# A change to a kernel

A Trainium2 kernel in raw Bass. Each change is traced through the code before it is run; then its result is given, and at the end why.

## The inputs

From the reference program:

~~~python
kernel_name = 'mk_adaln_d1_jaxref_r8_0e0a1a'
~~~

The reference program's inputs, by name, type and shape:

~~~text
L0_attn_hidden_states: float32 [32, 256, 128]
L0_attn_w_q: float32 [32, 128]
L0_attn_w_k: float32 [32, 128]
L0_attn_w_v: float32 [32, 128]
L0_attn_w_o: float32 [128, 32]
L0_attn_gate: float32 [1]
L0_attn_memory: float32 [32, 32]
L0_attn_memory_norm: float32 [32]
L0_ffn_w_gate: float32 [8, 128]
L0_ffn_W1: float32 [8, 128, 512]
L0_ffn_b1: float32 [8, 512]
L0_ffn_W2: float32 [8, 512, 128]
L0_ffn_b2: float32 [8, 128]
L0_c: float32 [32, 128]
L0_wmod: float32 [128, 768]
~~~

## The kernel

This version passes the check below. Parts that the changes do not touch are left out, as marked.

~~~python
import concourse.bass as bass
from concourse import mybir
from contextlib import ExitStack
import numpy as np
def build_adaln_block(nc, A):
    f32, f16 = mybir.dt.float32, mybir.dt.float16
    i32, u32 = mybir.dt.int32, mybir.dt.uint32
    ALU, ACT, AX = mybir.AluOpType, mybir.ActivationFunctionType, mybir.AxisListType
    ds = bass.ds
    BATCH, SEQ, D = 32, 256, 128
    DM = 32
    E, FF = 8, 512
    TOK = 128
    TILES = BATCH * SEQ // TOK
    PAIRS = BATCH // 2
    PT = 4
    W = D + 1
    LN_EPS, CLIP = 1e-5, 1e-6
    GPAIRS = (7, 5, 4)
    GROUPS = len(GPAIRS)
    PAIRS_TO = [sum(GPAIRS[:g + 1]) for g in range(GROUPS)]
    GT = tuple(n * PT for n in GPAIRS)
    G0 = tuple(PT * n - m for n, m in zip(PAIRS_TO, GT))
    GTM = max(GT)
    SLOT, SH = 2 * TOK, 2
    RING = 4
    ST = tuple(2 * TOK * n // SLOT + E - 1 for n in GT)
    S0 = tuple(sum(ST[:g]) for g in range(GROUPS + 1))
    SLOTS = S0[-1]
    LAG = 6
    BODY = 2 * RING
    TURNS = SLOTS // BODY
    JT = 2 * TOK * GTM // 2 // SLOT
    CH = 4
    CHUNKS = TILES // CH
    YRING = 8
    LN1 = (0, 2 * PT, 6 * PT, TILES)
    NORMS = [0] + [n // PT for n in LN1[1:-1]]
    EARLY = 2
    LOOPED = 4
    ZS = 8
    ZERO0 = tuple(sum(-(-s // ZS) for s in ST[:g]) for g in range(GROUPS + 1))
    MIX0 = S0[1] // BODY + 2
    MIXED = TURNS - MIX0
    KB = FF // 128
    ctx = ExitStack()
    with ctx:
        def sb(name, shape, dt):
            return ctx.enter_context(nc.sbuf_tensor(name, shape, dt))
        def pb(name, shape, dt):
            return ctx.enter_context(nc.psum_tensor(name, shape, dt))
        def sem(name):
            return ctx.enter_context(nc.semaphore(name))
        X = sb("X", [128, TILES * D], f32)
        GA = sb("GA", [128, BATCH * D], f32)
        ROW = sb("ROW", [128, TILES * 2 * D], f16)
# ... lines 57 to 69 left out
        mn2 = sb("mn2", [4 * DM, 1], f32)
        gate = sb("gate", [128, 1], f32)
        gate_terms = sb("gate_terms", [128, 8], f32)
        wvo = sb("wvo", [128, D], f32)
        memo = sb("memo", [4 * DM, D], f32)
        MEMO = sb("MEMO", [4 * DM, PAIRS, W], f32)
        MR = sb("MR", [4 * DM, 2, W], f32)
        wgT = sb("wgT", [128, E], f32)
        stats1 = sb("stats1", [128, TILES * 6], f32)
        mean1 = sb("mean1", [128, TILES], f32)
        rstd1 = sb("rstd1", [128, TILES], f32)
        shift1 = sb("shift1", [128, TILES], f32)
        ln1_scratch = sb("ln1_scratch", [128, 6 * TILES], f32)
        bound = sb("bound", [128, 8], f32)
        bound_all = sb("bound_all", [128, 8], f32)
        x_scales = sb("x_scales", [128, 12], f32)
        ATT = sb("ATT", [128, 8 * PT * D], f32)
        def attention(n, m=1):
            return ATT[:, n * PT * D:(n + m) * PT * D]
        XN, HT = (attention(n, 2).rearrange("p (b c) -> p b c", b=2) for n in (0, 2))
        T1, XN2, H2T = (attention(n) for n in (4, 6, 7))
        RL = sb("RL", [128, SEQ], f32)
        EX = sb("EX", [128, SEQ], f32)
        SIG = sb("SIG", [128, 2, SEQ], f32)
        KT = sb("KT", [128, 2, SEQ], f32)
        VP = sb("VP", [128, 2, PT, W], f32)
        AM = sb("AM", [128, 2, 3 * TOK], f32)
        DN = sb("DN", [128, 8], f32)
        RC = sb("RC", [128, 8], f32)
        stats2 = sb("stats2", [128, PT * 6], f32)
        meanvar2 = sb("meanvar2", [128, PT, 2], f32)
        rstd2 = sb("rstd2", [128, 3, PT], f32)
        HH = sb("HH", [128, PT * TOK], f16)
        HL = sb("HL", [128, PT * TOK], f16)
        identh = sb("identh", [128, 128], f16)
        wgh = sb("wgh", [128, 2 * E], f16)
        tiny = sb("tiny", [128, 1], f32)
        RT = sb("RT", [128, 12, GTM * E], f32)
        RS = sb("RS", [128, 12, GTM], f32)
        RC16 = sb("RC16", [128, GTM * E], f16)
        CW = sb("CW", [128, 2, TILES], f32)
        POS = sb("POS", [128, 2 * TILES], u32)
        EXPT = sb("EXPT", [128, SLOTS], i32)
        slot_ends = sb("slot_ends", [128, 3, E], f32)
        CMP = sb("CMP", [128, max(ST) * E], f32)
        iotaf = sb("iotaf", [128, 512], f32)
        iota_e = sb("iota_e", [128, GTM * E], f32)
        iota_j = sb("iota_j", [128, E * JT], f32)
        iota_s = sb("iota_s", [128, max(ST) * E], f32)
        notfirst = sb("notfirst", [128, E * TILES], f32)
        upper = sb("upper", [128, 128], f16)
        onesh = sb("onesh", [128, 128], f16)
        WST = sb("WST", [128, 2, E * FF], f32)
        W1S, W2S = (WST[:, n, :].bitcast(f16) for n in range(2))
        WT = sb("WT", [128, 2 * FF], f32)
        WP = WT[:].bitcast(f16).rearrange("p (i c) -> p i c", i=2)
        WCHUNKS = WST[:].rearrange("p n c -> p (n c)")
        YG = ROW[:].bitcast(f32)
        b1T = sb("b1T", [128, E * KB], f32)
        b2B = sb("b2B", [128, E * D], f32)
        w_parts = sb("w_parts", [128, 4], f32)
        w_bound = sb("w_bound", [128, 4], f32)
        w_bound_all = sb("w_bound_all", [128, 4], f32)
        f_scales = sb("f_scales", [128, 20], f32)
        zero = sb("zero", [128, 2 * D], f16)
        flag = sb("flag", [1, CHUNKS], f32)
        XT = WT[:].bitcast(f16).rearrange("p (r c) -> p r c", r=4)
        G = attention(0, 4).rearrange("p (r c) -> p r c", r=2)
        GH, GL = (attention(n, 2).bitcast(f16).rearrange("p (r c) -> p r c", r=2) for n in (4, 6))
        YR = VP[:].rearrange("p a b c -> p (a b c)")[:, 0:RING * SH * D].rearrange("p (r c) -> p r c", r=RING)
        psX = pb("psX", [128, 512], f32)
        psQK = pb("psQK", [128, 512], f32)
        psV = pb("psV", [128, 512], f32)
        psA = pb("psA", [128, 2048], f32)
        psS, psP = psA[:, 0:1024], psA[:, 1024:2048]
        psH = pb("psH", [128, 512], f32)
        psU = [[psA[:, 0:512], psA[:, 512:1024]], [psV[:], psH[:]]]
        psD = [psP[:, 0:512], psP[:, 512:1024]]
        xg = [nc.dram_tensor(f"slot_rows{g}", [ST[g] * SLOT, 2 * D], f16).ap() for g in range(GROUPS)]
        yg = [nc.dram_tensor(f"slot_out{g}", [ST[g] * SLOT, D], f32).ap() for g in range(GROUPS)]
        gsc = nc.dram_tensor("gate_rows", [BATCH, 2 * D], f32).ap()
        c_in, small_in, wmod_in, w_in = sem("c_in"), sem("small_in"), sem("wmod_in"), sem("w_in")
        x_in = [sem(f"x_in{n}") for n in range(8)]
        gr_out, ga_in, gb_in = sem("gr_out"), sem("ga_in"), sem("gb_in")
        ones_ready, const_ready, iota_done, route_const = sem("ones_ready"), sem("const_ready"), sem("iota_done"), sem("route_const")
        tiny_ready = sem("tiny_ready")
        zero_ready, zeroed = sem("zero_ready"), [sem(f"zeroed{g}") for g in range(GROUPS)]
        setup_link = sem("setup_link")
        c_exp, g_exp, silu_ready = sem("c_exp"), sem("g_exp"), sem("silu_ready")
        mod_mm, prep_mm, ga_mm, memo_ready, fold_ready = (sem("mod_mm"), sem("prep_mm"), sem("ga_mm"), sem("memo_ready"),
                                                            sem("fold_ready"))
        mod_ready, gr_ready, w_ready = sem("mod_ready"), sem("gr_ready"), sem("w_ready")
        ln1_var, ln1_ln, ln1_exp, ln1_ready = sem("ln1_var"), sem("ln1_ln"), sem("ln1_exp"), sem("ln1_ready")
        mr_in = [sem(f"mr_in{j}") for j in range(2)]
        bnd_ready, bnd_all, wb_ready, wb_all = sem("bnd_ready"), sem("bnd_all"), sem("wb_ready"), sem("wb_all")
        ws_ready, ws_high, ws_low, ws_moved = sem("ws_ready"), sem("ws_high"), sem("ws_low"), [sem(f"ws_moved{i}") for i in range(2)]
        xn_ready, xn_turned, hT_ready = sem("xn_ready"), sem("xn_turned"), sem("hT_ready")
        qk_done, rl_link, er_ready, sig_ready, kt_ready = (sem("qk_done"), sem("rl_link"), sem("er_ready"),
                                                           sem("sig_ready"), sem("kt_ready"))
        v_done, vp_ready, sc_done, av_done = sem("v_done"), sem("vp_ready"), sem("sc_done"), sem("av_done")
        am_ready, am_side, mem_done = sem("am_ready"), sem("am_side"), sem("mem_done")
        rc_link, rc_ready, t1_ready, t2_ready = sem("rc_link"), sem("rc_ready"), sem("t1_ready"), sem("t2_ready")
        var_ready, ln2_ln, ln2_exp, newton_link = (sem("var_ready"), sem("ln2_ln"),
                                                               sem("ln2_exp"), sem("newton_link"))
        xn2_ready, xn2_turned, h2t_ready = sem("xn2_ready"), sem("xn2_turned"), sem("h2t_ready")
        hi_ready, lo_ready, lg_done = sem("hi_ready"), sem("lo_ready"), sem("lg_done")
        parts_turned, row_ready = sem("parts_turned"), sem("row_ready")
        route_step, z_ready, ez_ready, choice_ready = sem("route_step"), sem("z_ready"), sem("ez_ready"), sem("choice_ready")
        rank_done, rbase_link, pos_ready = sem("rank_done"), sem("rbase_link"), sem("pos_ready")
        scattered = [sem(f"scattered{g}") for g in range(GROUPS)]
        xt_in = [sem(f"xt_in{k}") for k in range(RING)]
        y_out = [sem(f"y_out{k}") for k in range(RING)]
        up_done, g_ready = sem("up_done"), sem("g_ready")
        ghigh_ready, glow_ready, down_done, y_ready = sem("ghigh_ready"), sem("glow_ready"), sem("down_done"), sem("y_ready")
        gathered, scaled = [sem(f"gathered{n}") for n in range(2)], sem("scaled")
        half_in = [sem(f"half_in{h}") for h in range(2)]
        rows_in, mix_link, mixed, out_done = sem("rows_in"), sem("mix_link"), sem("mixed"), sem("out_done")
        block = ctx.enter_context(nc.Block())
        def ge(eng, s, v):
            if isinstance(v, int) and v <= 0:
                return
            eng.wait_ge(s, v)
        def links(eng, s, base):
            n = [0]
            def link(ins):
                n[0] += 1
                ins.then_inc(s, 1)
                eng.wait_ge(s, base + n[0])
            return link
        def steps(eng, step, route, after={}, weights=False, last=lambda: None, beside={}):
            for p in range(-1, 5):
                step(p, p % 2, p // 2, 0, **({"beside": beside[p]} if p in beside else {}))
                after.get(p, lambda: None)()
            for g, (first, end) in enumerate(((2, 4), (4, 6))):
                with eng.Fori(first, end) as n:
                    for k in range(2):
                        step(2 * n + 1 + k, 1 - k, n + k, g, **({"weights": (g, 2 * n - 4 + k)} if weights else {}))
                if g == 0:
                    route(g)
            for p in range(PAIRS - 3, PAIRS + 2):
                step(p, p % 2, p // 2, bisect(PAIRS_TO, p - 2))
                if p == PAIRS_TO[1] + 1:
                    route(1)
            last()
            route(GROUPS - 1)
        def ffn_loop(eng, stages, mix=None):
            offsets = [d for d, _, needs in stages if needs]
            held = [eng.alloc_register(f"expert{k}") for k in range(BODY)]
            free = max(2, -min(offsets))
            def fetch(n, lo):
                count = RING
                if isinstance(n, int):
                    count = min(count, SLOTS - BODY * n - lo)
                if count > 0:
                    eng.load(held[lo:lo + count], EXPT[0:1, ds(BODY * n + lo, count)])
            def turn(n, steps=BODY, mix=None):
                static = isinstance(n, int)
                for k in range(steps):
                    if k == free:
                        fetch(n, RING)
                    if k == RING + free:
                        fetch(n + 1, 0)
                    for d, run, needs in stages:
                        t, m = BODY * n + k + d, (k + d) // RING
                        if not static or 0 <= t < SLOTS:
                            run(t, (k + d) % RING, 2 * n + m,
                                eng.snap(held[(k + d) % BODY], min_val=0, max_val=E - 1) if needs else None)
                    if mix and k % 2:
                        mix(n - MIX0, n - MIX0, k // 2)
            fetch(0, 0)
            turn(0)
            if mix:
                with eng.Fori(1, MIX0) as n:
                    turn(n)
                with eng.Fori(MIX0, TURNS) as n:
                    turn(n, mix=mix)
            else:
                with eng.Fori(1, TURNS) as n:
                    turn(n)
            turn(TURNS, SLOTS - TURNS * BODY - min(d for d, _, _ in stages))
        def bisect(bounds, x):
            return sum(b <= x for b in bounds)
        def stored(k, slots):
            return len(range(k, slots, RING))
        def has(p):
            return not isinstance(p, int) or 0 <= p < PAIRS
        def product(kind, b, t, lo=0):
            o = (2 * kind + b) * 512 + t * W
            return psA[:, o + lo:o + W]
        LOCAL, MEMORY = 0, 1
        @block.sync
        def _(sp):
            sp.dma_start(cT[:], A["cT"]).then_inc(c_in, 16)
            sp.dma_start(wmod[:], A["wmod"]).then_inc(wmod_in, 16)
            xt = A["x"].rearrange("(t p) d -> p t d", p=128)
            Xv = X[:].rearrange("p (t d) -> p t d", d=D)
            sp.dma_start(Xv[:, 0:8, :], xt[:, 0:8, :]).then_inc(x_in[0], 16)
            for t, name in ((wqk, "wqkT"), (wv, "wv"), (woT, "woT"), (memT, "memT2"), (mn2, "mnorm2"), (gate, "gate"),
                            (wgT, "wgT")):
                sp.dma_start(t[:], A[name]).then_inc(small_in, 16)
            for n in range(1, 8):
                sp.dma_start(Xv[:, 8 * n:8 * n + 8, :], xt[:, 8 * n:8 * n + 8, :]).then_inc(x_in[n], 16)
            sp.wait_ge(gr_ready, 1)
            sp.dma_start(gsc, gate_pair[:, 0:2 * D]).then_inc(gr_out, 16)
            sp.wait_ge(gr_out, 16)
            sp.dma_start(GA[:, 2 * EARLY * D:].rearrange("p (b d) -> p b d", d=D),
                         gsc[2 * EARLY:, 0:D].rearrange("(o b) d -> o b d", o=1).broadcast_to([128, BATCH - 2 * EARLY, D])
                         ).then_inc(ga_in, 16)
            for n, name in enumerate(("W1", "W2")):
                sp.dma_start(WST[:, n, :].rearrange("p (k c) -> p k c", c=512), A[name].rearrange("p (k c) -> p k c", c=512)
                             ).then_inc(w_in, 16)
            sp.dma_start(b1T[:], A["b1T"]).then_inc(w_in, 16)
            sp.dma_start(b2B[:], A["b2"].rearrange("(o e) d -> o (e d)", o=1).broadcast_to([128, E * D])).then_inc(w_in, 16)
            xgu = [t.rearrange("(n p) d -> n p d", p=SLOT) for t in xg]
            ygu = [t.rearrange("(n t p) d -> n p t d", p=128, t=SH) for t in yg]
            def load(g, n, k):
                t = RING * n + k
                if isinstance(n, int):
                    g = bisect(S0, t) - 1
                    if t == S0[g]:
                        sp.wait_ge(scattered[g], 16 * 2 * GT[g])
                ge(sp, up_done, t - RING + 1)
                sp.dma_start_transpose(XT[:, k, :].rearrange("p (c r) -> p c r", c=2), xgu[g][t - S0[g]]).then_inc(xt_in[k], 16)
            def store(g, n, k):
                t = RING * n + k
                if isinstance(n, int):
                    g = bisect(S0, t) - 1
                sp.wait_ge(y_ready, t + 1)
                sp.dma_start(ygu[g][t - S0[g]], YR[:, k, :].rearrange("p (t d) -> p t d", t=SH)).then_inc(y_out[k], 16)
            def ring(n, g=None, h=None):
                for k in range(RING):
                    if not isinstance(n, int) or RING * n + k < SLOTS:
                        load(g, n, k)
                    if not isinstance(n, int) or LAG <= RING * n + k < SLOTS + LAG:
                        store(h, n + (k - LAG) // RING, (k - LAG) % RING)
            def move(c):
                if 0 <= c < 2 * E:
                    for i in range(2):
                        sp.wait_ge(ws_low, c + i + 1)
                        sp.dma_start(WCHUNKS[:, (c + i) * FF:(c + i + 1) * FF], WT[:, i * FF:(i + 1) * FF]).then_inc(ws_moved[i], 16)
            def clear(n):
                for g, a in enumerate(ZERO0[1:]):
                    if ZERO0[g] <= n < a:
                        s = (n - ZERO0[g]) * ZS
                        rows = xg[g][s * SLOT:min(s + ZS, ST[g]) * SLOT, :].rearrange("(t p) d -> p t d", p=128)
                        sp.dma_start(rows, zero[:].rearrange("p (o d) -> p o d", o=1).broadcast_to([128, rows.shape[1], 2 * D])
                                     ).then_inc(zeroed[g], 16)
            sp.wait_ge(zero_ready, 1)
            for p in range(LOOPED, PAIRS):
                sp.wait_ge(fold_ready, p - EARLY + 1)
                if p > LOOPED + 1:
                    sp.wait_ge(mem_done, p - 1)
                sp.dma_start(MR[:, p % 2, :], MEMO[:, p, :]).then_inc(mr_in[p % 2], 16)
                clear(p - LOOPED)
                move(2 * (p - LOOPED - 2))
            for i in range(2):
                sp.wait_ge(ws_moved[i], 16 * (E + 1))
            ring(0)
            sp.wait_ge(v_done, PAIRS)
            sp.dma_start(GA[:].rearrange("p (b d) -> p b d", d=D),
                         gsc[:, D:2 * D].rearrange("(o b) d -> o b d", o=1).broadcast_to([128, BATCH, D])).then_inc(gb_in, 16)
            ring(1)
            n = 2
            cuts = sorted(S0[1:] + tuple(s + LAG for s in S0[1:-1]))
            for cut in cuts:
                if cut // RING - n > 1:
                    with sp.Fori(n, cut // RING) as m:
                        ring(m, bisect(S0, RING * n) - 1, bisect(S0, RING * n - LAG) - 1)
                    n = cut // RING
                while n <= cut // RING:
                    ring(n)
                    n += 1
            while RING * n < SLOTS + LAG:
                ring(n)
                n += 1
            outv = A["out"].rearrange("(c t p) d -> c p t d", p=128, t=CH)
            with sp.Fori(0, CHUNKS - 1) as c:
                sp.wait_ge(mixed, c + 1)
                sp.dma_start(outv[c], X[:, ds(c * CH * D, CH * D)].rearrange("p (t d) -> p t d", d=D)).then_inc(out_done, 16)
            for h in range(2):
                sp.wait_ge(mixed, CHUNKS + h)
                first = (CHUNKS - 1) * CH + h * CH // 2
                sp.dma_start(outv[CHUNKS - 1][:, h * CH // 2:(h + 1) * CH // 2, :],
                             X[:, first * D:(first + CH // 2) * D].rearrange("p (t d) -> p t d", d=D)).then_inc(out_done, 16)
            sp.wait_ge(out_done, 16 * (CHUNKS + 1))
            for k in range(RING):
                sp.wait_ge(y_out[k], 16 * stored(k, SLOTS))
        @block.gpsimd
        def _(pool):
            nc.gpsimd.memset(ones[:], 1.0).then_inc(ones_ready, 1)
            nc.gpsimd.memset(ident[:], 0.0).then_inc(ones_ready, 1)
            nc.gpsimd.memset(mask[:], 1.0).then_inc(ones_ready, 1)
            pool.wait_ge(ones_ready, 3)
            nc.gpsimd.affine_select(out=ident[:], in_=ident[:], compare_op=ALU.not_equal, fill=1.0, base=0,
                                    pattern=[[-1, 128]], channel_multiplier=1).then_inc(const_ready, 1)
            nc.gpsimd.affine_select(out=mask[:], in_=mask[:], compare_op=ALU.is_ge, fill=0.0, base=0,
                                    pattern=[[1, TOK]], channel_multiplier=-1).then_inc(const_ready, 1)
            nc.gpsimd.memset(VP[:, :, :, 0:1], 1.0).then_inc(const_ready, 1)
            pool.wait_ge(const_ready, 3)
            nc.gpsimd.tensor_copy(identh[:], ident[:]).then_inc(const_ready, 1)
            nc.gpsimd.memset(tiny[:], LN_EPS).then_inc(tiny_ready, 1)
            nc.gpsimd.memset(zero[:], 0.0).then_inc(zero_ready, 1)
            for i in range(2):
                nc.gpsimd.memset(WP[:, i, 0:1], 0.0).then_inc(ws_moved[i], 16)
            nc.gpsimd.memset(onesh[:], 1.0).then_inc(iota_done, 1)
            nc.gpsimd.memset(upper[:], 0.0).then_inc(iota_done, 1)
            nc.gpsimd.memset(notfirst[:], 1.0).then_inc(iota_done, 1)
            io = iotaf[:].bitcast(i32)
            lists = ((iota_e, GTM * E, [[0, GTM], [1, E]], -E), (iota_j, E * JT, [[0, E], [SLOT, JT]], 0),
                     (iota_s, max(ST) * E, [[1, max(ST)], [0, E]], 0))
            for n, (t, size, pattern, low) in enumerate(lists):
                if n:
                    pool.wait_ge(iota_done, 3 + 2 * n)
                nc.gpsimd.iota(io[:, 0:size], pattern=pattern, base=low, channel_multiplier=0).then_inc(iota_done, 1)
                pool.wait_ge(iota_done, 4 + 2 * n)
                nc.gpsimd.tensor_copy(t[:], io[:, 0:size]).then_inc(iota_done, 1)
            nc.gpsimd.affine_select(out=upper[:], in_=upper[:], compare_op=ALU.is_gt, fill=-1.0, base=0,
                                    pattern=[[1, 128]], channel_multiplier=-1).then_inc(route_const, 1)
            for g in range(GROUPS):
                nf = notfirst[:, E * G0[g]:E * (G0[g] + GT[g])].rearrange("p (e t) -> p e t", t=GT[g])
                nc.gpsimd.affine_select(out=nf, in_=nf, compare_op=ALU.is_gt, fill=0.0, base=0,
                                        pattern=[[0, E], [1, GT[g]]], channel_multiplier=0).then_inc(route_const, 1)
            pool.wait_ge(bnd_ready, 1)
            nc.gpsimd.partition_all_reduce(bound_all[:, 0:3], bound[:, 0:3], 128, bass.bass_isa.ReduceOp.max).then_inc(bnd_all, 1)
            pool.wait_ge(bnd_all, 1)
            pool.wait_ge(ga_in, 16)
            pool.wait_ge(w_ready, 1)
            for p in range(EARLY, PAIRS):
                ge(pool, fold_ready, p - EARLY)
                for b in range(2):
                    h = slice(b * 64, b * 64 + DM)
                    nc.gpsimd.tensor_tensor(MEMO[h, p, 1:W], GA[h, (2 * p + b) * D:(2 * p + b + 1) * D], memo[h, :],
                                            ALU.mult).then_inc(memo_ready, 1)
                pool.wait_ge(memo_ready, 2 * (p - EARLY + 1))
                pair = GA[:, 2 * p * D:2 * (p + 1) * D].rearrange("p (b d) -> p b d", b=2)
                nc.gpsimd.tensor_tensor(pair, pair, wvo[:].rearrange("p (o d) -> p o d", o=1).broadcast_to([128, 2, D]),
                                        ALU.mult).then_inc(fold_ready, 1)
            pool.wait_ge(wb_ready, 1)
            nc.gpsimd.partition_all_reduce(w_bound_all[:, 0:3], w_bound[:, 0:3], 128, bass.bass_isa.ReduceOp.max).then_inc(wb_all, 1)
            def scatter(g):
                pool.wait_ge(zeroed[g], 16 * (ZERO0[g + 1] - ZERO0[g]))
                pool.wait_ge(pos_ready, g + 1)
                pool.wait_ge(row_ready, PAIRS_TO[g])
                for t in range(G0[g], G0[g] + GT[g]):
                    for k in range(2):
                        nc.gpsimd.indirect_dma_start(
                            xg[g], bass.IndirectOffsetOnAxis(ap=POS[:, k * TILES + t:k * TILES + t + 1], axis=0),
                            ROW[:, t * 2 * D:(t + 1) * 2 * D], None).then_inc(scattered[g], 16)
            def gather(c, g):
                if c >= YRING:
                    pool.wait_ge(mixed, c - YRING + 1)
                for n in range(2 * CH):
                    if c == CHUNKS - 1:
                        k, t = n // 2 % 2, n // 4 * 2 + n % 2
                        done = half_in[n // 4]
                    else:
                        k, t = n // CH, n % CH
                        done = gathered[c % 2]
                    o, i = ((c % YRING) * 2 * CH + k * CH + t) * D, k * TILES + c * CH + t
                    nc.gpsimd.indirect_dma_start(
                        YG[:, o:o + D], None, yg[g],
                        bass.IndirectOffsetOnAxis(ap=POS[:, i:i + 1], axis=0)).then_inc(done, 16)
                    if n == 2 and c:
                        landed(c - 1)
            def landed(c):
                pool.wait_ge(gathered[c % 2], 16 * 2 * CH * (c // 2 + 1))
                nc.gpsimd.memset(flag[:, c:c + 1], 0.0).then_inc(rows_in, 1)
            for g in range(GROUPS):
                scatter(g)
            for g in range(GROUPS):
                pool.wait_ge(scattered[g], 16 * 2 * GT[g])
            for g in range(GROUPS):
                for k in range(RING):
                    pool.wait_ge(y_out[k], 16 * stored(k, S0[g + 1]))
                for c in range(G0[g] // CH, (G0[g] + GT[g]) // CH):
                    gather(c, g)
        @block.scalar
        def _(act):
            nc.scalar.preload_act_table_set("natural_log_exp_and_others")
            act.wait_ge(c_in, 16)
            nc.scalar.activation(c_den[:], cT[:], ACT.Exp, scale=-1.0).then_inc(c_exp, 1)
            act.wait_ge(small_in, 16 * 7)
            nc.scalar.activation(gate_terms[:, 0:1], gate[:], ACT.Exp, scale=-1.0).then_inc(g_exp, 1)
            def weights_high(pair, n):
                c = 2 * pair
                for i in range(2):
                    ge(act, ws_moved[i], 16 * (pair + 1))
                    nc.scalar.activation(WP[:, i, 0:FF], WCHUNKS[:, ds((c + i) * FF, FF)], ACT.Copy,
                                         scale=f_scales[:, n:n + 1]).then_inc(ws_high, 1)
            def rows(s):
                ge(act, parts_turned, s + 1)
                nc.scalar.activation(ROW[:, ds(s * PT * 2 * D, PT * 2 * D)], psH[:].bitcast(f16), ACT.Copy).then_inc(row_ready, 1)
            def first_norm(n):
                a, b = LN1[n:n + 2]
                act.wait_ge(ln1_var, n + 1)
                nc.scalar.activation(ln1_scratch[:, a:b], ln1_scratch[:, 2 * TILES + a:2 * TILES + b], ACT.Ln).then_inc(ln1_ln, 1)
                act.wait_ge(ln1_ln, n + 1)
                nc.scalar.activation(rstd1[:, a:b], ln1_scratch[:, a:b], ACT.Exp, scale=-0.5).then_inc(ln1_exp, 1)
            first_norm(0)
            def step(p, j, half, g, weights=None):
                q, r = p - 1, p - 2
                if has(r):
                    if isinstance(r, int) and r == 0:
                        act.wait_ge(tiny_ready, 1)
                    ge(act, var_ready, r + 1)
                    nc.scalar.activation(rstd2[:, 1, :], meanvar2[:, :, 1], ACT.Ln, bias=tiny[:]).then_inc(ln2_ln, 1)
                    ge(act, ln2_ln, r + 1)
                    nc.scalar.activation(rstd2[:, 2, :], rstd2[:, 1, :], ACT.Exp, scale=-0.5).then_inc(ln2_exp, 1)
                if has(p - 3):
                    rows(p - 3)
                if has(p):
                    ge(act, qk_done, p + 1)
                    ge(act, sig_ready, p)
                    nc.scalar.activation(RL[:], psQK[:, 0:SEQ], ACT.Relu, scale=-1.0).then_inc(rl_link, 1)
                    ge(act, rl_link, p + 1)
                    nc.scalar.activation(EX[:], RL[:], ACT.Exp, scale=-1.0).then_inc(er_ready, 1)
                if has(q):
                    ge(act, am_ready, q + 1)
                    nc.scalar.activation(AM[:, :, TOK:SEQ], psS.rearrange("p (b c) -> p b c", b=2)[:, :, TOK:SEQ],
                                         ACT.Copy).then_inc(am_side, 1)
                if weights is not None:
                    act.wait_ge(ws_ready, 4)
                    weights_high(weights[1], weights[0])
                if has(r):
                    ge(act, xn2_turned, r + 1)
                    ge(act, lo_ready, r)
                    if isinstance(r, int) and r == 0:
                        act.wait_ge(bnd_all, 2)
                    for b in range(2):
                        last = nc.scalar.activation(
                            H2T[:, b * SEQ:(b + 1) * SEQ], psH[:, b * SEQ:(b + 1) * SEQ], ACT.Identity,
                            bias=modT[:, ds(3 * BATCH + 2 * r + b, 1)], scale=modT[:, ds(4 * BATCH + 2 * r + b, 1)])
                    last.then_inc(h2t_ready, 1)
                    ge(act, h2t_ready, r + 1)
                    ge(act, parts_turned, r)
                    nc.scalar.activation(HH[:], H2T[:], ACT.Copy).then_inc(hi_ready, 1)
                if has(p + 1):
                    if isinstance(p, int) and p + 1 in NORMS:
                        act.wait_ge(ln1_ready, NORMS.index(p + 1) + 1)
                    ge(act, xn_turned, p)
                    for t in range(PT):
                        last = nc.scalar.activation(XN[:, 1 - j, t * D:(t + 1) * D], X[:, ds((p + 1) * PT * D + t * D, D)],
                                                    ACT.Identity, bias=shift1[:, ds((p + 1) * PT + t, 1)],
                                                    scale=rstd1[:, ds((p + 1) * PT + t, 1)])
                    last.then_inc(xn_ready, 1)
                if has(p):
                    ge(act, sig_ready, p + 1)
                    for b in range(2):
                        last = nc.scalar.activation(KT[b * 64:b * 64 + DM, j, :], SIG[b * 64 + DM:b * 64 + 64, j, :],
                                                    ACT.Copy)
                    last.then_inc(kt_ready, 1)
                if has(p):
                    ge(act, v_done, p + 1)
                    ge(act, av_done, p - 1)
                    if isinstance(p, int) and p == 0:
                        act.wait_ge(const_ready, 4)
                    nc.scalar.activation(VP[:, j, :, 1:W], psV[:].rearrange("p (t d) -> p t d", d=D),
                                         ACT.Copy).then_inc(vp_ready, 1)
                if has(p + 1):
                    if isinstance(p, int) and p == -1:
                        act.wait_ge(mod_ready, 1)
                    ge(act, xn_turned, p + 2)
                    ge(act, v_done, p)
                    for b in range(2):
                        last = nc.scalar.activation(
                            HT[:, 1 - j, b * SEQ:(b + 1) * SEQ], psX[:, b * SEQ:(b + 1) * SEQ], ACT.Identity,
                            bias=modT[:, ds(2 * (p + 1) + b, 1)], scale=modT[:, ds(BATCH + 2 * (p + 1) + b, 1)])
                    last.then_inc(hT_ready, 1)
            def route(g):
                ge(act, z_ready, g + 1)
                nc.scalar.activation(RT[:, 1, :], RT[:, 0, :], ACT.Exp, scale=x_scales[:, 4:5]).then_inc(ez_ready, 1)
            def last_rows():
                rows(PAIRS - 1)
            steps(act, step, route, {0: lambda: first_norm(1), 2: lambda: first_norm(2), 4: lambda: act.wait_ge(ln1_ready, 3)},
                  weights=True, last=last_rows)
            def gelu(t, k, n, e):
                ge(act, up_done, t + 1)
                ge(act, glow_ready, t - 1)
                for m in range(KB):
                    last = nc.scalar.activation(G[:, k % 2, m * SLOT:(m + 1) * SLOT],
                                                psU[k % 2][m // 2][:, m % 2 * SLOT:(m % 2 + 1) * SLOT],
                                                ACT.Gelu, bias=b1T[:, ds(e * KB + m, 1)], scale=f_scales[:, 2:3])
                last.then_inc(g_ready, 1)
            act.wait_ge(pos_ready, 1)
            ffn_loop(act, ((0, gelu, True),))
            act.wait_ge(pos_ready, GROUPS)
            for first, last in ((MIXED, YRING), (YRING, CHUNKS - 1)):
                with act.Fori(first, last) as c:
                    ge(act, rows_in, c + 1)
                    for k in range(2):
                        for t in range(CH):
                            y = YG[:, ds((c - first // YRING * YRING) * 2 * CH * D + (k * CH + t) * D, D)]
                            done = nc.scalar.activation(y, y, ACT.Copy, scale=CW[:, k, ds(c * CH + t, 1)])
                    done.then_inc(scaled, 1)
        TOP, TINY = 2.0 ** 14, 2.0 ** -40
        def pow2(link, out, x):
            link(nc.vector.tensor_scalar(out.bitcast(i32), x.bitcast(i32), 0x7F800000, None, ALU.bitwise_and))
        @block.vector
        def _(dve):
# ... lines 569 to 575 left out
            def moments(link, sv, mean, d, v):
                link(nc.vector.tensor_tensor(mean, sv[:, 1, :], sv[:, 4, :], ALU.add))
                link(nc.vector.tensor_tensor(d, sv[:, 1, :], sv[:, 4, :], ALU.subtract))
                link(nc.vector.tensor_tensor(v, sv[:, 2, :], sv[:, 5, :], ALU.add))
                link(nc.vector.tensor_scalar(mean, mean, 0.5, None, ALU.mult))
                link(nc.vector.scalar_tensor_tensor(out=d, in0=d, scalar=0.25, in1=d, op0=ALU.mult, op1=ALU.mult))
                link(nc.vector.tensor_scalar(v, v, 1.0 / D, LN_EPS, ALU.mult, ALU.add))
                return nc.vector.tensor_tensor(v, v, d, ALU.add)
            def newton(link, y, v, a):
                link(nc.vector.scalar_tensor_tensor(out=a, in0=y, scalar=-0.5, in1=v, op0=ALU.mult, op1=ALU.mult))
                link(nc.vector.tensor_tensor(a, a, y, ALU.mult))
                return nc.vector.scalar_tensor_tensor(out=y, in0=a, scalar=1.5, in1=y, op0=ALU.add, op1=ALU.mult)
            def tiles(a, b):
                for t in range(a, b):
                    if t % 8 == 0:
                        dve.wait_ge(x_in[t // 8], 16)
                    last = nc.vector.bn_stats(stats1[:, t * 6:t * 6 + 6], X[:, t * D:t * D + D])
                return last
            def statistics(n, done=0):
                a, b = LN1[n:n + 2]
                link(tiles(max(a, done), b))
                sv = stats1[:, 6 * a:6 * b].rearrange("p (t k) -> p k t", k=6)
                moments(link, sv, mean1[:, a:b], m[1][:, a:b], m[2][:, a:b]).then_inc(ln1_var, 1)
            def refine(n):
                a, b = LN1[n:n + 2]
                dve.wait_ge(ln1_exp, n + 1)
                link(newton(link, rstd1[:, a:b], m[2][:, a:b], m[3][:, a:b]))
                nc.vector.scalar_tensor_tensor(out=shift1[:, a:b], in0=mean1[:, a:b], scalar=-1.0, in1=rstd1[:, a:b],
                                               op0=ALU.mult, op1=ALU.mult).then_inc(ln1_ready, 1)
# ... lines 605 to 642 left out
            def norm(out, x, mean, rstd):
                return nc.vector.tensor_scalar(out, x, mean, rstd, ALU.subtract, ALU.mult)
            def weights_low(c, n):
                for i in range(2):
                    ge(dve, ws_high, c + i + 1)
                    nc.vector.scalar_tensor_tensor(out=WP[:, i, FF:2 * FF], in0=WCHUNKS[:, ds((c + i) * FF, FF)],
                                                   scalar=f_scales[:, n:n + 1], in1=WP[:, i, 0:FF], op0=ALU.mult,
                                                   op1=ALU.subtract).then_inc(ws_low, 1)
# ... lines 651 to 653 left out
                def inverse(kind, n):
                    d, c = (t[:, 4 * kind:4 * kind + 4] for t in (DN, RC))
                    nc.vector.tensor_scalar(d.rearrange("p (k t) -> p k t", k=2), dens[:, 2 * kind:2 * kind + 2], CLIP, None,
                                            ALU.max).then_inc(rc_link, 1)
                    ge(dve, rc_link, n)
                    nc.vector.reciprocal(c, d).then_inc(rc_ready, 1)
                    ge(dve, rc_ready, n)
# ... lines 661 to 719 left out
            def route(g):
                link = route_link
                gt, first, n = GT[g], G0[g], GT[g] * E
                flat = lambda k: RT[:, k, 0:n]
                te = lambda k: flat(k).rearrange("p (t e) -> p t e", e=E)
# ... lines 725 to 731 left out
                dve.wait_ge(bnd_all, 2)
                dve.wait_ge(route_const, GROUPS + 1)
                less = iota_e[:, 0:n]
                link(nc.vector.tensor_reduce(row(0), lg, AX.X, ALU.max))
                tt(te(0), lg, wide(0), ALU.subtract).then_inc(z_ready, 1)
                ge(dve, z_ready, g + 1)
                def first_of(mask_):
                    link(nc.vector.tensor_reduce(row(5), te(5), AX.X, ALU.min))
                    link(tt(te(mask_), te(5), wide(5), ALU.is_equal))
# ... lines 741 to 791 left out
            def weight_bound(k, n, a, b):
                return nc.vector.tensor_reduce(w_parts[:, k:k + 1], WST[:, n, a:b], AX.X, ALU.max, apply_absolute_value=True)
            EDGE = E * FF // 4
            def first_bound():
                dve.wait_ge(w_in, 64)
                weight_bound(0, 0, 0, EDGE)
            def middle_bounds():
                weight_bound(1, 0, EDGE, E * FF)
                weight_bound(2, 1, 0, E * FF - EDGE)
            def last_bound():
                link(weight_bound(3, 1, E * FF - EDGE, E * FF))
                nc.vector.tensor_reduce(w_bound[:, 0:2], w_parts[:].rearrange("p (n k) -> p n k", k=2), AX.X, ALU.max)
                nc.vector.tensor_reduce(w_bound[:, 2:3], b1T[:], AX.X, ALU.max, apply_absolute_value=True).then_inc(wb_ready, 1)
# ... lines 805 to 818 left out
            SECOND_HALF, BESIDE = 40, 6
            def second_statistics():
                statistics(1)
                refine(1)
            def bounds_and_tiles():
                scales()
                tiles(LN1[2], SECOND_HALF)
            def last_refine():
                refine(2)
                middle_bounds()
            steps(dve, step, route, {0: second_statistics, 1: bounds_and_tiles, 2: lambda: statistics(2, SECOND_HALF + BESIDE), 3: last_refine, 4: weight_scales},
                  weights=True, beside={2: lambda: tiles(SECOND_HALF, SECOND_HALF + BESIDE), 3: first_bound, 4: last_bound})
            def split(t, k, n, e):
                ge(dve, g_ready, t + 1)
                ge(dve, down_done, t - 1)
                nc.vector.tensor_scalar(GH[:, k % 2, :], G[:, k % 2, :], f_scales[:, 3:4], None, ALU.mult).then_inc(ghigh_ready, 1)
                ge(dve, ghigh_ready, t + 1)
                nc.vector.scalar_tensor_tensor(out=GL[:, k % 2, :], in0=G[:, k % 2, :], scalar=f_scales[:, 3:4],
                                               in1=GH[:, k % 2, :], op0=ALU.mult, op1=ALU.subtract).then_inc(glow_ready, 1)
            def rows(t, k, n, e):
                ge(dve, down_done, t + 1)
                ge(dve, y_out[k], 16 * n)
                halves = lambda ap: ap.rearrange("p (h d) -> p h d", h=SH)
                bias = b2B[:, ds(e * D, D)].rearrange("p (o d) -> p o d", o=1).broadcast_to([128, SH, D])
                nc.vector.scalar_tensor_tensor(out=halves(YR[:, k, :]), in0=halves(psD[k % 2][:, 0:SH * D]),
                                               scalar=f_scales[:, 4:5], in1=bias, op0=ALU.mult, op1=ALU.add).then_inc(y_ready, 1)
            def mix(c, place, part, base=None, by_act=False):
                y = YG[:, ds(place * 2 * CH * D, 2 * CH * D)].rearrange("p (k t d) -> p k t d", k=2, t=CH)
                if part == 0:
                    dve.wait_ge(gb_in, 16)
                    ge(dve, rows_in, c + 1)
                    cw = CW[:, :, ds(c * CH, CH)].rearrange("p k (t o) -> p k t o", o=1).broadcast_to([128, 2, CH, D])
                    nc.vector.tensor_tensor(y, y, cw, ALU.mult).then_inc(mix_link, 1)
                    return
                if part == 1 and by_act:
                    ge(dve, scaled, c - MIXED + 1)
                else:
                    ge(dve, mix_link, (3 * c if base is None else base) + part)
                if part == 1:
                    nc.vector.tensor_tensor(y[:, 0], y[:, 0], y[:, 1], ALU.add).then_inc(mix_link, 1)
                elif part == 2:
                    yb = y[:, 0].rearrange("p (b t) d -> p b t d", t=2)
                    gb = GA[:, ds(c * CH // 2 * D, CH // 2 * D)].rearrange("p (b o d) -> p b o d", o=1, d=D)\
                        .broadcast_to([128, CH // 2, 2, D])
                    nc.vector.tensor_tensor(yb, yb, gb, ALU.mult).then_inc(mix_link, 1)
                else:
                    x = X[:, ds(c * CH * D, CH * D)].rearrange("p (t d) -> p t d", d=D)
                    nc.vector.tensor_tensor(x, x, y[:, 0], ALU.add).then_inc(mixed, 1)
            dve.wait_ge(pos_ready, GROUPS)
            ffn_loop(dve, ((-3, rows, True), (-1, split, False)), mix)
            for first, last in ((MIXED, YRING), (YRING, CHUNKS - 1)):
# ... lines 870 to 872 left out
            def mix_half(h, base):
                c, t = CHUNKS - 1, CH // 2
                first = c * CH + h * t
                y = YG[:, (c - YRING) * 2 * CH * D:(c - YRING + 1) * 2 * CH * D].rearrange(
                    "p (k h t d) -> p k h t d", k=2, h=2, t=t)[:, :, h]
                dve.wait_ge(half_in[h], 16 * CH)
                cw = CW[:, :, first:first + t].rearrange("p k (t o) -> p k t o", o=1).broadcast_to([128, 2, t, D])
                nc.vector.tensor_tensor(y, y, cw, ALU.mult).then_inc(mix_link, 1)
# ... lines 881 to 891 left out
        def _(pe):
# ... lines 893 to 906 left out
            def first_gates():
                pe.wait_ge(gr_ready, 1)
                for b in range(2 * EARLY):
                    last = mm(psH[:, b * D:(b + 1) * D], ident[0:BATCH, b:b + 1].broadcast_to([BATCH, 128]), gate_pair[:, 0:D],
                              start=True, stop=True)
                last.then_inc(ga_mm, 1)
            def step(p, j, half, g):
# ... lines 914 to 975 left out
                if has(p):
# ... lines 977 to 985 left out
                    if not isinstance(p, int) or p >= LOOPED:
                        pe.wait_ge(mr_in[j], 16 * (half - LOOPED // 2 + 1))
                    elif p >= EARLY:
                        pe.wait_ge(memo_ready, 2 * (p - EARLY + 1))
                    for b in range(2):
# ... lines 991 to 994 left out
            def route(g):
                pe.wait_ge(route_const, GROUPS + 1)
                pe.wait_ge(choice_ready, g + 1)
                pe.wait_ge(vp_ready, min(PAIRS, PAIRS_TO[g] + 2))
                pe.wait_ge(row_ready, PAIRS_TO[g])
                n = GT[g] * E
                mm(psV[:, 0:n], upper[:], RC16[:, 0:n], start=True, stop=True)
                mm(psH[:, 0:n].rearrange("p (e t) -> p e t", e=E), onesh[:], RC16[:, 0:n].rearrange("p (t e) -> p e t", e=E),
                   start=True, stop=True).then_inc(rank_done, 1)
                pe.wait_ge(rbase_link, g + 1)
            steps(pe, step, route, {-1: first_gates})
            def up(t, k, n, e):
                ge(pe, xt_in[k], 16 * (n + 1))
                ge(pe, g_ready, t - 1)
                for m in range(KB):
                    o = psU[k % 2][m // 2][:, m % 2 * SLOT:(m % 2 + 1) * SLOT]
                    for c, (a, b) in enumerate(((0, 0), (0, 1), (1, 0))):
                        last = mm(o, W1S[:, ds(e * 2 * FF + a * FF + m * 128, 128)], XT[:, k, b * SLOT:(b + 1) * SLOT],
                                  start=(c == 0), stop=(c == 2))
                last.then_inc(up_done, 1)
            def down(t, k, n, e):
                ge(pe, glow_ready, t + 1)
                ge(pe, y_ready, t - 1)
                for h in range(SH):
                    for m in range(KB):
                        i = m * SLOT + h * TOK
                        for c, (a, b) in enumerate(((GH, 0), (GH, 1), (GL, 0))):
                            last = mm(psD[k % 2][:, h * D:(h + 1) * D], a[:, k % 2, i:i + TOK],
                                      W2S[:, ds(e * 2 * FF + b * FF + m * D, D)],
                                      start=(m == 0 and c == 0), stop=(m == KB - 1 and c == 2))
                last.then_inc(down_done, 1)
# ... lines 1026 to 1031 left out
def kernel(**inputs):
# ... lines 1033 to 1051 left out
    A = {k: nc.dram_tensor("in_" + k, v.shape, mybir.dt.float32, kind="ExternalInput").ap() for k, v in arrays.items()}
    A["out"] = nc.dram_tensor("out", (8192, 128), mybir.dt.float32, kind="ExternalOutput").ap()
# ... lines 1054 to 1057 left out
~~~

## The check

Each version is built for the chip and then run in the instruction-level simulator with its race detector on. The run must end, and the outputs must be finite and agree with the reference within bounds. A version can fail by a data race, a semaphore race, a deadlock, NaN or inf, wrong values, a read of memory that it has not written, or a refusal by the build. The simulator fills memory that was never written with NaN and refuses most reads of bytes that still belong to an earlier tile. The race detector takes semaphore waits and drains, with what follows from them, as order. Queue order serves between TensorE's matmuls and transposes, except in the row-tile case below; on another engine it does not order a compute instruction's write after an earlier compute instruction's read, whatever the distance. It also counts as data races, when nothing orders them, two engines on one PSUM bank and 32-partition quadrant, reads included; two matmuls from different row tiles of one tiling mode into one bank and quadrant; and two Pool instructions in which different Q7 cores both read or both write the same 16 partitions, the cores being counted from each operand's start partition. A wait on an engine's compute instruction covers its earlier compute instructions. Most reads of SBUF or PSUM bytes last written under another tensor's name are refused, padding included.

## Change 1, to the kernel above

~~~diff
--- before.py
+++ after.py
@@ -412,6 +412,7 @@
                 pool.wait_ge(row_ready, PAIRS_TO[g])
                 for t in range(G0[g], G0[g] + GT[g]):
                     for k in range(2):
+                        ge(pool, scattered[g], 16 * (2 * (t - G0[g]) + k - 1))
                         nc.gpsimd.indirect_dma_start(
                             xg[g], bass.IndirectOffsetOnAxis(ap=POS[:, k * TILES + t:k * TILES + t + 1], axis=0),
                             ROW[:, t * 2 * D:(t + 1) * 2 * D], None).then_inc(scattered[g], 16)
@@ -425,6 +426,11 @@
                     else:
                         k, t = n // CH, n % CH
                         done = gathered[c % 2]
+                    if g < GROUPS - 1:
+                        if n > 1:
+                            pool.wait_ge(gathered[c % 2], 16 * (2 * CH * (c // 2) + n - 1))
+                        elif c:
+                            pool.wait_ge(gathered[(c - 1) % 2], 16 * (2 * CH * ((c - 1) // 2 + 1) + n - 1))
                     o, i = ((c % YRING) * 2 * CH + k * CH + t) * D, k * TILES + c * CH + t
                     nc.gpsimd.indirect_dma_start(
                         YG[:, o:o + D], None, yg[g],
~~~

### Trace

1. The hunks, in order.
 - Hunk 1, `scatter`: a Pool wait on `scattered[g]` for `16 * (2 * (t - G0[g]) + k - 1)` before each indirect DMA from `ROW` to `xg[g]`, indexed by `POS`.
 - Hunk 2, `gather`: for `g < GROUPS - 1`, a Pool wait on `gathered[c % 2]` (n > 1) or on `gathered[(c - 1) % 2]` (n is 0 or 1, c > 0) before each DMA from `yg[g]` to `YG`.
 No buffer, shape, bank or operand changes.

2. Constants: `GPAIRS = (7, 5, 4)` and `PT = 4` give `GT = (28, 20, 16)` and `G0 = (0, 28, 48)`. With `CH = 4`, CHUNKS is 16; group 0 gathers chunks 0 to 6, group 1 chunks 7 to 11, group 2 chunks 12 to 15.

3. Can a scatter wait be unreachable? Let i = 2*(t - G0[g]) + k. At i = 0 and 1 the thresholds are -16 and 0, and `ge` returns at once. At i = 2 it is 16 with 32 promised; at i = 30 it is 464 with 480 promised; at the last, i = 55, it is 864 with 880 promised. Groups 1 and 2 start from zero on their own semaphores. The threshold always lies 16 below what has been issued, so no hang arises here.

4. Can a gather wait be unreachable? For c = 0, n = 2 it is 16 with 32 issued. For c = 1, n = 0 it is `gathered[0]` at 16*(8+0-1) = 112 with 128 issued; n = 1 asks 128, the whole of chunk 0. For c = 7, n = 5: `gathered[1]` at 16*(24+4) = 448 with 464 issued. For c = 11, n = 7: 16*(40+6) = 736 with 752 issued. Every threshold can be reached. `landed(c - 1)` at n = 2 still waits the full count, and `rows_in` is unchanged.

5. Which increments can satisfy the first real scatter wait? Issued by then: DMA 0 (t = 0, k = 0) and DMA 1 (t = 0, k = 1), both `.then_inc(scattered[g], 16)`, with nothing between them, since the threshold at i = 1 is 0. The wait at i = 2 asks 16. Each DMA posts sixteen +1 writes from engines that finish independently. The Trainium skill, on why a DMA increments by 16, says that two in-flight DMAs sharing one semaphore let an intermediate threshold be met by the later one's early completions. So 16 may be DMA 0 complete, DMA 1 complete, or a mixture.

6. Does issue order on the Pool queue close that? The skill's DMA page says that two DMAs through the same engine are not ordered in their writes and that nothing orders DMAs across the 16 engines. `zeroed[g]`, `pos_ready` and `row_ready` are waited once before the loop and do not separate DMA 0 from DMA 1. Nothing else stands between them.

7. Does it persist in a middle trip? At i = 30, DMAs 0 to 29 have been issued. The preceding wait asked for 16*28 with 29 issued, so DMAs 28 and 29 can both be outstanding, and the new threshold of 16*29 can again be met by either. The ambiguity recurs in every group.

8. How do the printed older waits compare? `scattered[g]` was waited only at `16 * 2 * GT[g]`, the total, which has only one set of contributors. `gathered` alternates by parity, and `landed(c - 1)` requires the full count before chunk c + 1 adds to that semaphore. `y_out[k]` is drained by `rows` through `ge(dve, y_out[k], 16 * n)` before the next store of that slot. Those partial counts have one meaning; the new ones do not.

9. Do the gather waits have the same form? At c = 0, n = 2, two gathers share `gathered[0]` and the wait asks 16. At c = 1, n = 0 the wait asks 112 with gathers 6 and 7 of chunk 0 possibly both open. The n = 1 wait asks all 128 and is exact, but the others are ambiguous.

10. Does any consumer get data early? SP still waits for the scatter total before loading, Pool still waits for it before gathers, and `rows_in` follows complete chunks. Data dependencies stay covered, so neither wrong values nor a data race follows. The fault lies in what the partial wait means to the semaphore check.

11. Weighing: no space, legality or NaN route appears, and the unseen lines add no waits between consecutive Pool DMAs in `scatter`. The first fault met is the wait at i = 2 in `scatter(0)`, reached on every schedule; the gather ones come later. The forecast is a semaphore race on `scattered[0]`. The remaining doubt is whether the simulator treats DMAs of one Pool queue as completing in order.

Verdict before the run: it fails with a semaphore race (chance of passing: 14 in 100).

### Result

The version failed with a semaphore race.

~~~text
SemaphoreRace: Pool (I-724) waits for semaphore $189 scattered0 >= 16, which can be met by Pool (I-718) (incremented it to 16) and also by Pool (I-721) (incremented it to 32): on hardware the wait may pass after either.
~~~

## Trying a fix

Steps 5 and 9 found this fault. The message gives `scattered0 >= 16`, met by Pool I-718 or I-721, the first two scatters. The repair tried here keeps one open DMA per counter at the throttled places: two counters alternating by DMA keep two in flight, in `scatter` and likewise in `gather`.

~~~diff
--- before.py
+++ after.py
@@ -177,10 +177,10 @@
         route_step, z_ready, ez_ready, choice_ready = sem("route_step"), sem("z_ready"), sem("ez_ready"), sem("choice_ready")
         rank_done, rbase_link, pos_ready = sem("rank_done"), sem("rbase_link"), sem("pos_ready")
-        scattered = [sem(f"scattered{g}") for g in range(GROUPS)]
+        scattered = [[sem(f"scattered{g}_{k}") for k in range(2)] for g in range(GROUPS)]
         xt_in = [sem(f"xt_in{k}") for k in range(RING)]
         y_out = [sem(f"y_out{k}") for k in range(RING)]
         up_done, g_ready = sem("up_done"), sem("g_ready")
         ghigh_ready, glow_ready, down_done, y_ready = sem("ghigh_ready"), sem("glow_ready"), sem("down_done"), sem("y_ready")
-        gathered, scaled = [sem(f"gathered{n}") for n in range(2)], sem("scaled")
+        gathered, scaled = [[sem(f"gathered{n}_{k}") for k in range(2)] for n in range(2)], sem("scaled")
         half_in = [sem(f"half_in{h}") for h in range(2)]
         rows_in, mix_link, mixed, out_done = sem("rows_in"), sem("mix_link"), sem("mixed"), sem("out_done")
@@ -288,5 +288,6 @@
                     g = bisect(S0, t) - 1
                     if t == S0[g]:
-                        sp.wait_ge(scattered[g], 16 * 2 * GT[g])
+                        for s in scattered[g]:
+                            sp.wait_ge(s, 16 * GT[g])
                 ge(sp, up_done, t - RING + 1)
                 sp.dma_start_transpose(XT[:, k, :].rearrange("p (c r) -> p c r", c=2), xgu[g][t - S0[g]]).then_inc(xt_in[k], 16)
@@ -413,8 +414,8 @@
                 for t in range(G0[g], G0[g] + GT[g]):
                     for k in range(2):
-                        ge(pool, scattered[g], 16 * (2 * (t - G0[g]) + k - 1))
+                        ge(pool, scattered[g][k], 16 * (t - G0[g]))
                         nc.gpsimd.indirect_dma_start(
                             xg[g], bass.IndirectOffsetOnAxis(ap=POS[:, k * TILES + t:k * TILES + t + 1], axis=0),
-                            ROW[:, t * 2 * D:(t + 1) * 2 * D], None).then_inc(scattered[g], 16)
+                            ROW[:, t * 2 * D:(t + 1) * 2 * D], None).then_inc(scattered[g][k], 16)
             def gather(c, g):
                 if c >= YRING:
@@ -426,10 +427,10 @@
                     else:
                         k, t = n // CH, n % CH
-                        done = gathered[c % 2]
+                        done = gathered[c % 2][n % 2]
                     if g < GROUPS - 1:
                         if n > 1:
-                            pool.wait_ge(gathered[c % 2], 16 * (2 * CH * (c // 2) + n - 1))
+                            pool.wait_ge(gathered[c % 2][n % 2], 16 * (CH * (c // 2) + n // 2))
                         elif c:
-                            pool.wait_ge(gathered[(c - 1) % 2], 16 * (2 * CH * ((c - 1) // 2 + 1) + n - 1))
+                            pool.wait_ge(gathered[(c - 1) % 2][n % 2], 16 * CH * ((c - 1) // 2 + 1))
                     o, i = ((c % YRING) * 2 * CH + k * CH + t) * D, k * TILES + c * CH + t
                     nc.gpsimd.indirect_dma_start(
@@ -439,10 +440,12 @@
                         landed(c - 1)
             def landed(c):
-                pool.wait_ge(gathered[c % 2], 16 * 2 * CH * (c // 2 + 1))
+                for s in gathered[c % 2]:
+                    pool.wait_ge(s, 16 * CH * (c // 2 + 1))
                 nc.gpsimd.memset(flag[:, c:c + 1], 0.0).then_inc(rows_in, 1)
             for g in range(GROUPS):
                 scatter(g)
             for g in range(GROUPS):
-                pool.wait_ge(scattered[g], 16 * 2 * GT[g])
+                for s in scattered[g]:
+                    pool.wait_ge(s, 16 * GT[g])
             for g in range(GROUPS):
                 for k in range(RING):
~~~

Each new wait asks for everything issued so far on its counter, and the next increment there is issued after the wait, so each threshold has one meaning. Totals become 16 * GT[g] per scatter counter and 16 * CH per chunk per gather counter, all reachable. Five more semaphores are needed; numbering from $189 suggests room below 256. A left-out use of either list would break the build, which seems unlikely. Chance of passing: 91 in 100.

The patched version passed the check.

The run confirms that the split counters pass the check. The `scatter` half and the `gather` half were not run apart, so no run shows that the `gather` half is needed. The patch cures the fault: two DMAs can still be open at the throttled places, and no overlap is given up. Its price is five more semaphores. The room for them was read from $189, a guess that the build bore out, as was the absence of left-out uses.

## Why change 1 failed

The deciding rule is in the message and in the Trainium skill's account of the increment by 16: DMAs that share a semaphore finish independently, so a count that open DMAs can reach in more than one way does not show which of them has finished. The kernel before the change waited on `scattered[g]` and `gathered[c % 2]` only at full counts.

On a chip an early pass would only disturb the pacing. SP and Pool still wait for all of `scattered[g]`, `landed` still waits for each full chunk but the last, and `mix_half` still waits for the full count of each half of the last one on `half_in`, so no data is read early. That is inferred from the code, not run.

The trace in hindsight. The forecast before the run was right, and steps 5 and 6 decided it. The recount gives 464 against 480 issued and 864 against 880 in `scatter`, and 112 against 128, 448 against 464 and 736 against 752 in `gather`. The result settles step 11's doubt: the check does not take DMAs of the Pool queue as completing in order. The message did not reach the ambiguous gather waits of step 9. The patched version does not have them, since `16 * (CH * (c // 2) + n // 2)` is the whole count issued on `gathered[c % 2][n % 2]`, and `16 * CH * ((c - 1) // 2 + 1)` is the whole count issued on `gathered[(c - 1) % 2][n % 2]`.

To carry over. For a wait for at least a count, list the increments of that semaphore that the wait does not mean to count. Each is safe if it is ordered after the wait, or after the increments that the wait counts. If it is ordered after neither and is as large as one of them, like the DMAs' 16 here, it can stand in for that one, and issuing the DMAs from one queue does not order their completions.
